# A change to a kernel

A Trainium2 kernel in Tile for eight cores. Each change is traced through the code before it is run; then its result is given, and at the end why.

## The reference

~~~python
import numpy as np
import jax
import jax.numpy as jnp
def _softmax(x, axis=-1):
    return jax.nn.softmax(x, axis=axis)
def _gelu(x):
    return jax.nn.gelu(x, approximate=True)
def _silu(x):
    return jax.nn.silu(x)
def _sigmoid(x):
    return jax.nn.sigmoid(x)
def _layernorm(x, axis=-1, eps=1e-05):
    m = jnp.mean(x, axis=axis, keepdims=True)
    v = jnp.var(x, axis=axis, keepdims=True)
    return (x - m) / jnp.sqrt(v + eps)
def _scatter_add(tgt, idx, src, axis=0):
    return tgt.at[idx].add(src)
def _segment_sum(src, seg, n):
    return jax.ops.segment_sum(src, seg, n)
kernel_name = 'mk_seq_preln_d1_jaxref_r8_780300'
def setup_float32(seed: int=0):
    np.random.seed(seed)
    _w = jnp.asarray
    def _L0_attn_setup():
        import jax, jax.numpy as jnp
        import numpy as np
        NUM_HEADS = 16
        def _l2_normalize_complex(z):
            n = jnp.sqrt(jnp.sum(jnp.abs(z) ** 2, axis=-1, keepdims=True))
            return z / n
        key = jax.random.key(0)
        k1, k2, k3, k4 = jax.random.split(key, 4)
        B, S, D = (4, 512, 256)
        scale = 1.0 / np.sqrt(D)
        return {'x': jax.random.normal(k1, (B, S, D), dtype=jnp.float32), 'W_q': jax.random.normal(k2, (D, D), dtype=jnp.float32) * scale, 'W_kv': jax.random.normal(k3, (D, D), dtype=jnp.float32) * scale, 'W_o': jax.random.normal(k4, (D, D), dtype=jnp.float32) * scale}
    _L0_attn_in = _L0_attn_setup()
    def _L0_ffn_setup():
        import jax, jax.numpy as jnp
        import numpy as np
        B_, S, D = (2, 256, 256)
        F_ = 1024
        R = 16
        H = 16
        HD = D // H
        MOD_SCALE = 0.1
        EPS = 1e-06
        def _rmsnorm(x, w):
            v = jnp.mean(x * x, axis=-1, keepdims=True)
            return x * jax.lax.rsqrt(v + EPS) * w
        def _attention(x, Wq, Wk, Wv, Wo):
            b, s, d = x.shape
            q = (x @ Wq.T).reshape(b, s, H, HD)
            k = (x @ Wk.T).reshape(b, s, H, HD)
            v = (x @ Wv.T).reshape(b, s, H, HD)
            scores = jnp.einsum('bqhd,bkhd->bhqk', q, k) / np.sqrt(HD).astype(np.float32)
            causal = jnp.tril(jnp.ones((s, s), bool))
            scores = jnp.where(causal, scores, jnp.finfo(scores.dtype).min)
            probs = jax.nn.softmax(scores, axis=-1)
            out = jnp.einsum('bhqk,bkhd->bqhd', probs, v).reshape(b, s, d)
            return out @ Wo.T
        key = jax.random.key(0)
        ks = jax.random.split(key, 12)
        sd = 0.02
        return {'hidden_states': jax.random.normal(ks[0], (B_, S, D), jnp.float32), 'ln1_w': jnp.ones((D,), jnp.float32), 'ln2_w': jnp.ones((D,), jnp.float32), 'Wq': jax.random.normal(ks[1], (D, D), jnp.float32) * sd, 'Wk': jax.random.normal(ks[2], (D, D), jnp.float32) * sd, 'Wv': jax.random.normal(ks[3], (D, D), jnp.float32) * sd, 'Wo': jax.random.normal(ks[4], (D, D), jnp.float32) * sd, 'A': jax.random.normal(ks[5], (D, R), jnp.float32) * (0.01 / np.sqrt(D)), 'B': jax.random.normal(ks[6], (R, F_), jnp.float32) * (0.01 / np.sqrt(R)), 'W_in_base': jax.random.normal(ks[7], (F_, D), jnp.float32) * sd, 'W_up_base': jax.random.normal(ks[8], (F_, D), jnp.float32) * sd, 'W_down': jax.random.normal(ks[9], (D, F_), jnp.float32) * sd}
    _L0_ffn_in = _L0_ffn_setup()
    _d = {'L0_attn_x': _L0_attn_in['x'], 'L0_attn_W_q': _L0_attn_in['W_q'], 'L0_attn_W_kv': _L0_attn_in['W_kv'], 'L0_attn_W_o': _L0_attn_in['W_o'], 'L0_ffn_ln1_w': _L0_ffn_in['ln1_w'], 'L0_ffn_ln2_w': _L0_ffn_in['ln2_w'], 'L0_ffn_Wq': _L0_ffn_in['Wq'], 'L0_ffn_Wk': _L0_ffn_in['Wk'], 'L0_ffn_Wv': _L0_ffn_in['Wv'], 'L0_ffn_Wo': _L0_ffn_in['Wo'], 'L0_ffn_A': _L0_ffn_in['A'], 'L0_ffn_B': _L0_ffn_in['B'], 'L0_ffn_W_in_base': _L0_ffn_in['W_in_base'], 'L0_ffn_W_up_base': _L0_ffn_in['W_up_base'], 'L0_ffn_W_down': _L0_ffn_in['W_down']}
    _x0 = _d['L0_attn_x']
    _d['L0_attn_x'] = jax.random.normal(jax.random.fold_in(jax.random.key(0), 1), (1, 1024, 256), dtype=_x0.dtype)
    del _x0
    return _d
def reference_float32(L0_attn_x, L0_attn_W_q, L0_attn_W_kv, L0_attn_W_o, L0_ffn_ln1_w, L0_ffn_ln2_w, L0_ffn_Wq, L0_ffn_Wk, L0_ffn_Wv, L0_ffn_Wo, L0_ffn_A, L0_ffn_B, L0_ffn_W_in_base, L0_ffn_W_up_base, L0_ffn_W_down):
    def _L0_attn_ref(x, W_q, W_kv, W_o):
        import jax, jax.numpy as jnp
        import numpy as np
        NUM_HEADS = 16
        def _l2_normalize_complex(z):
            n = jnp.sqrt(jnp.sum(jnp.abs(z) ** 2, axis=-1, keepdims=True))
            return z / n
        B, S, D = x.shape
        H = NUM_HEADS
        hd = D // H
        q = (x @ W_q.T).reshape(B, S, H, hd)
        kv = (x @ W_kv.T).reshape(B, S, H, hd)
        qf = jnp.fft.fft(q, axis=-1)
        kvf = jnp.fft.fft(kv, axis=-1)
        qf = _l2_normalize_complex(qf)
        kvf = _l2_normalize_complex(kvf)
        kvf = jnp.cumsum(kvf, axis=1)
        qv = qf * kvf
        values_hat = jnp.fft.ifft(qv, axis=-1).real.astype(x.dtype)
        values_hat = values_hat.reshape(B, S, D)
        return values_hat @ W_o.T
    def _L0_ffn_ref(hidden_states, ln1_w, ln2_w, Wq, Wk, Wv, Wo, A, B, W_in_base, W_up_base, W_down):
        import jax, jax.numpy as jnp
        import numpy as np
        B_, S, D = (2, 256, 256)
        F_ = 1024
        R = 16
        H = 16
        HD = D // H
        MOD_SCALE = 0.1
        EPS = 1e-06
        def _rmsnorm(x, w):
            v = jnp.mean(x * x, axis=-1, keepdims=True)
            return x * jax.lax.rsqrt(v + EPS) * w
        def _attention(x, Wq, Wk, Wv, Wo):
            b, s, d = x.shape
            q = (x @ Wq.T).reshape(b, s, H, HD)
            k = (x @ Wk.T).reshape(b, s, H, HD)
            v = (x @ Wv.T).reshape(b, s, H, HD)
            scores = jnp.einsum('bqhd,bkhd->bhqk', q, k) / np.sqrt(HD).astype(np.float32)
            causal = jnp.tril(jnp.ones((s, s), bool))
            scores = jnp.where(causal, scores, jnp.finfo(scores.dtype).min)
            probs = jax.nn.softmax(scores, axis=-1)
            out = jnp.einsum('bhqk,bkhd->bqhd', probs, v).reshape(b, s, d)
            return out @ Wo.T
        residual = hidden_states
        x = _rmsnorm(hidden_states, ln1_w)
        attn = _attention(x, Wq, Wk, Wv, Wo)
        mod = MOD_SCALE * jnp.tanh(attn @ A)
        h = _rmsnorm(residual, ln2_w)
        gate_pre = h @ W_in_base.T + mod * (h @ A) @ B
        gate = jax.nn.silu(gate_pre)
        up = h @ W_up_base.T
        mlp_out = gate * up @ W_down.T
        return residual + mlp_out
    x = L0_attn_x
    x = x + _L0_attn_ref(_layernorm(x, axis=-1), L0_attn_W_q, L0_attn_W_kv, L0_attn_W_o)
    x = x + _L0_ffn_ref(_layernorm(x, axis=-1), L0_ffn_ln1_w, L0_ffn_ln2_w, L0_ffn_Wq, L0_ffn_Wk, L0_ffn_Wv, L0_ffn_Wo, L0_ffn_A, L0_ffn_B, L0_ffn_W_in_base, L0_ffn_W_up_base, L0_ffn_W_down)
    return x
_drawn_inputs = setup_float32
def setup_float32(seed=0):
    import zlib
    import numpy as np
    out = dict(_drawn_inputs(seed))
    spreads = {'L0_ffn_ln1_w': (1.0, 0.6), 'L0_ffn_ln2_w': (1.0, 0.6)}
    factors = {'L0_ffn_Wq': 64.0,
     'L0_ffn_Wk': 64.0,
     'L0_ffn_Wv': 64.0,
     'L0_ffn_Wo': 64.0,
     'L0_ffn_A': 64.0,
     'L0_ffn_B': 64.0,
     'L0_ffn_W_in_base': 3.098,
     'L0_ffn_W_up_base': 3.048,
     'L0_ffn_W_down': 3.063}
    for name, (base, spread) in spreads.items():
        noise = np.random.default_rng([zlib.crc32(name.encode()), seed]).standard_normal(out[name].shape)
        drawn = base * np.exp(spread * noise) if base else spread * noise
        out[name] = jnp.asarray(drawn.astype(out[name].dtype))
    for name, factor in factors.items():
        out[name] = (out[name] * factor).astype(out[name].dtype)
    return out
def setup_inputs():
    return {k: jnp.asarray(v).astype(jnp.bfloat16) for k, v in setup_float32(0).items()}
def reference(**inputs):
    out = reference_float32(**{k: v.astype(jnp.float32) for k, v in inputs.items()})
    return jax.tree.map(lambda v: v.astype(jnp.bfloat16), out)
~~~

## The kernel

This version passes the check below.

~~~python
import numpy as np
import ml_dtypes
from concourse import mybir
import concourse.bass as bass
from concourse.replica_groups import CoreAddress, get_dma_mask_from_physical, logical_to_physical_core_id
AF = mybir.ActivationFunctionType
AL = mybir.AluOpType
AX = mybir.AxisListType
BF = mybir.dt.bfloat16
F32 = mybir.dt.float32
EN = mybir.EngineType
NEG = -1.0e30
ONES2 = 1.0019378662109375
ALL8 = ("core_a", "core_b", "hbm")
PLAN = '''
N00*3 N01 N00 N01*2 N00 N01 N00 N01*2 N11 R00 N11 R01 N11*2 M01 R11 M00 N10 E00a N10*3 S000 S010 S000 S010 S000 S010
S000 S010 R10 S000 S010 S000 S010 S000 S010 N20 X000 N20*3 X010 R20 M10 N21 E10a N21*3 S110 S101 S110 S101 S110 S101
R21 S110 S101 S111 S101*2 S111 N30 S111 X110 S111*3 P00 N30*3 X101 R30 M20 X111 S100 N31 S100*3 N31 E20a N31*2 X100
R31 S210 N40 S210*3 S211 N40 S211 N40*2 S211 X210 S211 S201 S211 S201*4 P01 P10 R40 X211 M30 N41 S200*3 E30a S200
N41*2 X201 N41 S311*2 R41 N50 S311*2 X200 N50*2 S300 N51 S300*3 N51 X311 N51 P21 P20 R50 X300 M40 N60 S310*3 N60
S310 N60 E40a S301 N61 S301*3 X310 N61*2 S400*4 P11 R60 X301 M50 X400 T00 S410 S401 S410 S401*2 S410*2 T01 E50d X401
X410 S411*3 M60 W00d S500 S510 S500 S510 S500 S510 E60a S500 S510 S500 S510 S500 S510 U10 X411 X500 P31 P41 S600
S610 S600 S610 S600 S610 S600 S610 S600 S610 P30 P40 U11 X600 n0 T10 T11 P51 P50 P61 W10a P60 U00 n1 U01 V10d V00a
'''.split()
def input_shard_spec():
    return {"L0_attn_x": (None, ALL8, None)}
def _constants():
    j = np.arange(8)
    d = np.arange(16)
    c = np.cos(2 * np.pi * np.outer(d, j) / 16)
    s = np.sin(2 * np.pi * np.outer(d, j) / 16)
    alt = (-1.0) ** d
    dre, dim = c / 4.0, -s / 4.0
    dim[:, 0] = alt / 4.0
    ga1, ga2, gb = c / 8.0, -c / 8.0, -s / 8.0
    ga1[:, 0] = 1.0 / 16
    ga2[:, 0] = alt / 16
    gb[:, 0] = 0.0
    e8 = np.eye(8)
    dft = np.concatenate([np.kron(e8, dre), np.kron(e8, dim)], 1)
    inv = np.concatenate([np.kron(e8, ga1), np.kron(e8, ga2), np.kron(e8, gb)], 1)
    w = np.array([1.0] + [2.0] * 7)
    ss = np.kron(np.eye(16), np.outer(w, np.ones(8)))
    ident = np.eye(128)
    i = np.arange(128)
    mask = np.where(i[None, :] <= i[:, None], 0.0, NEG)
    def halves(m):
        h = m.reshape(2, 64, 128).transpose(1, 0, 2).reshape(64, 256)
        return np.concatenate([h, h], 0)
    idh, mkh = halves(ident), halves(mask)
    for p in (63, 127):
        idh[p, 128:192], idh[p, 192:256] = 1.0, 0.0
        mkh[p, 192:256] = NEG
    bdm = (i[:, None] // 16 == np.arange(8)[None, :]).astype(float)
    crit = np.concatenate([dft, ident, ss], 1)
    rest = np.concatenate([inv, idh, mkh, bdm], 1)
    cen = np.concatenate([np.eye(256) - 1.0 / 256, np.full((256, 1), 1.0 / 256)], 1)
    sgn = np.concatenate([np.full((256,), -1.0), [1.0]])
    cen = np.concatenate([cen[:128], cen[128:], np.broadcast_to(sgn, (128, 257))], 1)
    before = (np.arange(8)[None, :] < np.arange(8)[:, None]).astype(np.float32)
    before = np.ascontiguousarray(np.broadcast_to(before[:, None, :], (8, 128, 8)))
    return crit.astype(ml_dtypes.bfloat16), rest.astype(ml_dtypes.bfloat16), cen.astype(ml_dtypes.bfloat16), before
def kernel(tc, ins, outs):
    nc = tc.nc
    out = outs[0]
    crit_np, rest_np, cen_np, before_np = _constants()
    crit_d = nc.inline_tensor(crit_np, name="c_crit")
    rest_d = nc.inline_tensor(rest_np, name="c_rest")
    cen_d = nc.inline_tensor(cen_np, name="c_cen")
    before_d = nc.inline_tensor(before_np, name="c_before")
    groups = [list(range(8))]
    mm = nc.tensor.matmul
    with tc.sbuf_pool(name="sb", bufs=1) as sb, tc.psum_pool(name="ps", bufs=1) as ps:
        uid = [0]
        def psum(tag, shape, dt=F32):
            uid[0] += 1
            return ps.tile(shape, dt, name=f"{tag}{uid[0]}", tag=tag, bufs={"nat": 2, "st": 3, "o": 1}[tag])
        def act(o, i, func, **kw):
            nc.scalar.activation(out=o, in_=i, func=func, **kw)
        def evac(eng, o, i):
            if eng == "a":
                act(o, i, AF.Copy)
            else:
                nc.vector.tensor_copy(out=o, in_=i)
        def sbt(name, shape, dt=BF):
            return sb.tile(shape, dt, name=name)
        x_sb = sbt("x_sb", [128, 256])
        crit = sbt("crit", [128, 384])
        rest = sbt("rest", [128, 712])
        cen = sbt("cen", [128, 771])
        wq1 = sbt("wq1", [128, 2, 256])
        wkv1 = sbt("wkv1", [128, 2, 256])
        wo1 = sbt("wo1", [128, 2, 256])
        before = sbt("before", [128, 8], F32)
        lnw = sbt("lnw", [128, 4])
        lnf = sbt("lnf", [128, 4], F32)
        wqk = sbt("wqk", [128, 4, 256])
        wv = sbt("wv", [128, 2, 256])
        woa = sbt("woa", [128, 2, 256])
        amat = sbt("amat", [128, 2, 16])
        bmat = sbt("bmat", [16, 1024])
        win = sbt("win", [128, 8, 256])
        wup = sbt("wup", [128, 8, 256])
        wdn = sbt("wdn", [128, 2, 1024])
        tot_all = sbt("tot_all", [128, 8, 2], F32)
        qk = sbt("qk", [128, 2, 8, 128])
        vall = sbt("vall", [128, 8, 34])
        mod_all = sbt("mod_all", [128, 8, 16])
        out_all = sbt("out_all", [128, 8, 256])
        wz = sbt("wz", [128, 128])
        eps = sbt("eps", [128, 2], F32)
        ones = sbt("ones", [128, 128], F32)
        mxt = [sbt(f"mxt{i}", [128, 3, 128]) for i in range(3)]
        dft, ident, ssw = crit[:, 0:128], crit[:, 128:256], crit[:, 256:384]
        inv = rest[:, 0:192]
        idh = rest[:, 192:448].rearrange("p (a b) -> p a b", a=2)
        mkh = rest[:, 448:704].rearrange("p (a b) -> p a b", a=2)
        bdm = rest[:, 704:712]
        order = tc.manual_schedule(engines={EN.PE, EN.Activation, EN.DVE, EN.Pool, EN.SP})
        coll = tc.collective(
            replica_groups=groups,
            shared_outs=[tot_all[:], qk[:], vall[:], mod_all[:], out_all[:]],
            sems=7,
        )
        with order:
            nc.scalar.preload_act_table_set("natural_log_exp_and_others")
            nc.sync.dma_start(out=x_sb[:], in_=ins["L0_attn_x"][0, :, :])
            nc.sync.dma_start(out=crit[:], in_=crit_d[:, :])
            nc.sync.dma_start(out=wkv1[:], in_=ins["L0_attn_W_kv"][:, :].rearrange("(b p) i -> p b i", p=128))
            nc.sync.dma_start(out=wq1[:], in_=ins["L0_attn_W_q"][:, :].rearrange("(b p) i -> p b i", p=128))
            nc.sync.dma_start(out=wo1[:], in_=ins["L0_attn_W_o"][:, :].rearrange("(b p) i -> p b i", p=128))
            nc.sync.dma_start(out=cen[:], in_=cen_d[:, :])
            nc.sync.dma_start(out=rest[:], in_=rest_d[:, :])
            nc.vector.memset(wz[:].bitcast(F32), 0.0)
            nc.vector.memset(eps[:, 0:1], 1e-5)
            nc.vector.memset(eps[:, 1:2], 1e-11)
            nc.vector.memset(qk[:, 0].rearrange("p a b -> p (a b)").bitcast(F32), 0.0)
            nc.gpsimd.memset(qk[:, 1].rearrange("p a b -> p (a b)").bitcast(F32), ONES2)
            nc.gpsimd.memset(vall[:].rearrange("p a b -> p (a b)").bitcast(F32), ONES2)
            for t in mxt:
                nc.gpsimd.memset(t[:].rearrange("p a b -> p (a b)").bitcast(F32), 0.0)
            nc.vector.memset(ones[:], 1.0)
            for n, key in enumerate(("L0_ffn_Wq", "L0_ffn_Wk")):
                nc.sync.dma_start(out=wqk[:, 2 * n:2 * n + 2, :], in_=ins[key][:, :].rearrange("(b p) i -> p b i", p=128))
            nc.sync.dma_start(out=wv[:], in_=ins["L0_ffn_Wv"][:, :].rearrange("(b p) i -> p b i", p=128))
            nc.sync.dma_start(out=woa[:], in_=ins["L0_ffn_Wo"][:, :].rearrange("(b p) i -> p b i", p=128))
            pid = nc.sync.partition_id()
            nc.sync.dma_start(out=before[:], in_=before_d[bass.ds(pid, 1), :, :].rearrange("a p r -> (a p) r"))
            src = ins["L0_ffn_W_in_base"][:, :].rearrange("(b p) i -> p b i", p=128)
            for h in range(2):
                nc.sync.dma_start(out=win[:, 2 * h:2 * h + 2, :], in_=src[:, 2 * h:2 * h + 2, :])
            nc.gpsimd.dma_start(out=amat[:], in_=ins["L0_ffn_A"][:, :].rearrange("(b p) i -> p b i", p=128))
            with nc.allow_non_contiguous_dma(reason="small strided parameter loads"):
                nc.gpsimd.dma_start(out=lnw[:, 0:2], in_=ins["L0_ffn_ln1_w"][:].rearrange("(b p) -> p b", p=128))
                nc.gpsimd.dma_start(out=lnw[:, 2:4], in_=ins["L0_ffn_ln2_w"][:].rearrange("(b p) -> p b", p=128))
        with coll as cc, tc.manual_schedule(engines={EN.PE, EN.Activation, EN.DVE, EN.Pool, EN.SP}):
            st6 = sbt("st6", [128, 6], F32)
            mv = sbt("mv", [128, 2], F32)
            rs = sbt("rs", [128, 1], F32)
            xl = sbt("xl", [128, 256])
            nc.vector.bn_stats(out=st6[:], in_=x_sb[:])
            nc.vector.bn_aggr(out=mv[:], in_=st6[:])
            act(rs[:], mv[:, 1:2], AF.Ln, bias=eps[:, 0:1])
            act(rs[:], rs[:], AF.Exp, scale=-0.5)
            nc.vector.tensor_scalar(out=xl[:], in0=x_sb[:], scalar1=mv[:, 0:1], scalar2=rs[:], op0=AL.subtract, op1=AL.mult)
            dmean = sbt("dmean", [128, 2, 128])
            nc.gpsimd.tensor_scalar(out=dmean[:, 0], in0=ident, scalar1=mv[:, 0:1], scalar2=None, op0=AL.mult)
            dm32 = sbt("dm32", [128, 128], F32)
            nc.gpsimd.tensor_scalar(out=dm32[:], in0=ident, scalar1=mv[:, 0:1], scalar2=None, op0=AL.mult)
            nc.gpsimd.tensor_tensor(out=dmean[:, 1], in0=dm32[:], in1=dmean[:, 0], op=AL.subtract)
            wf = sbt("wf", [128, 2, 2, 2, 128])
            xt = sbt("xt", [128, 2, 128])
            ob = psum("o", [128, 512])
            def warm(n, dst=None):
                d = psum("st", [128, 128])[:] if dst is None else dst
                for _ in range(n):
                    mm(d, lhsT=wz[:], rhs=wz[:], start=True, stop=True)
            def fold(n, w):
                for ib in range(2):
                    p = psum("st", [128, 2, 128])
                    for o in range(2):
                        mm(p[:, :, 64 * o:64 * o + 64], lhsT=w[:, o, ib * 128:(ib + 1) * 128],
                           rhs=dft.rearrange("p (c f) -> p c f", c=2), start=True, stop=True)
                    evac("ad"[ib], wf[:, n, ib], p[:])
            def spectra(n):
                p = psum("nat", [128, 2, 128])[:]
                for c in range(2):
                    for ib in range(2):
                        mm(p[:, c, :], lhsT=wf[:, n, ib, c, :], rhs=xt[:, ib, :], start=ib == 0, stop=ib == 1)
                sq = sbt(f"sq{n}", [128, 2, 128])
                act(sq[:], p, AF.Square)
                return p, sq
            def norms(n, sq):
                s_p = psum("st", [128, 128])
                for c in range(2):
                    mm(s_p[:], lhsT=ssw, rhs=sq[:, c], start=c == 0, stop=c == 1)
                r = sbt(f"rn{n}", [128, 128], F32)
                act(r[:], s_p[:], AF.Ln)
                act(r[:], r[:], AF.Exp, scale=-0.5)
                return r
            warm(22)
            fold(0, wkv1)
            xt_p = psum("nat", [128, 2, 128], BF)
            for b in range(2):
                nc.tensor.transpose(xt_p[:, b, :], xl[:, b * 128:(b + 1) * 128], ident)
            nc.vector.tensor_copy(out=xt[:], in_=xt_p[:])
            fold(1, wq1)
            spk, sqk = spectra(0)
            spq, sqq = spectra(1)
            wot = sbt("wot", [128, 2, 257])
            def wotr(vb):
                p = psum("st", [128, 257])
                for o in range(2):
                    mm(p[:], lhsT=wo1[:, o, vb * 128:(vb + 1) * 128], rhs=cen[:, 257 * o:257 * o + 257], start=o == 0, stop=o == 1)
                nc.vector.tensor_copy(out=wot[:, vb], in_=p[:])
            wotr(0)
            rk = norms(0, sqk)
            wotr(1)
            wof = sbt("wof", [128, 3, 257])
            def wofold(m):
                p = psum("st", [128, 257])
                for vb in range(2):
                    mm(p[64 * vb:64 * vb + 64, :], lhsT=inv[:, 64 * m:64 * m + 64], rhs=wot[:, vb, :], start=True, stop=True)
                return p
            rq = norms(1, sqq)
            kn = sbt("kn", [128, 2, 128], F32)
            tot = sbt("tot", [128, 2], F32)
            for c in range(2):
                nc.vector.tensor_tensor_reduce(out=kn[:, c, :], in0=spk[:, c, :], in1=rk[:], scale=1.0, scalar=0.0,
                                               op0=AL.mult, op1=AL.add, accum_out=tot[:, c:c + 1])
            cc.remote_dma_broadcast_einops(tot_all[:], tot[:], remote_sem=cc.sems[0], repeat="R p c -> S p R c")
            cc.wait_inc(cc.sems[0], 16, acquire=[tot_all[:]])
            nc.gpsimd.tensor_copy(out=lnf[:], in_=lnw[:])
            nc.gpsimd.dma_start(out=bmat[:], in_=ins["L0_ffn_B"][:, :])
            nc.vector.memset(win[0:1, 4, 0:1], 0.0)
            src = ins["L0_ffn_W_in_base"][:, :].rearrange("(b p) i -> p b i", p=128)
            for h in range(2, 4):
                nc.sync.dma_start(out=win[:, 2 * h:2 * h + 2, :], in_=src[:, 2 * h:2 * h + 2, :])
            src = ins["L0_ffn_W_up_base"][:, :].rearrange("(b p) i -> p b i", p=128)
            for h in range(4):
                nc.sync.dma_start(out=wup[:, 2 * h:2 * h + 2, :], in_=src[:, 2 * h:2 * h + 2, :])
            src = ins["L0_ffn_W_down"][:, :].rearrange("(b p) i -> p b i", p=128)
            for b in range(2):
                for h in range(2):
                    nc.sync.dma_start(out=wdn[:, b, 512 * h:512 * h + 512], in_=src[:, b, 512 * h:512 * h + 512])
            w0 = wofold(0)
            act(wof[:, 0], w0[:], AF.Copy)
            w1 = wofold(1)
            act(wof[:, 1], w1[:], AF.Copy)
            w2 = wofold(2)
            act(wof[:, 2], w2[:], AF.Copy)
            x1_p = ob[:, 0:257]
            for z in range(2):
                mm(x1_p, lhsT=dmean[:, z], rhs=cen[:, 514:771], start=z == 0, stop=False)
            mm(x1_p[:, 0:256], lhsT=ident, rhs=x_sb[:], start=False, stop=False)
            qn = sbt("qn", [128, 2, 128], F32)
            kc = sbt("kc", [128, 2, 128], F32)
            def scan(c):
                nc.vector.tensor_tensor_scan(out=kc[:, c, :], data0=ones[:], data1=kn[:, c, :], initial=0.0, op0=AL.mult, op1=AL.add)
            scan(0)
            nc.vector.tensor_tensor(out=qn[:], in0=spq, in1=rq[:, None, :].to_broadcast([128, 2, 128]), op=AL.mult)
            scan(1)
            m_p = psum("st", [128, 2, 16])
            for vb in range(2):
                for o in range(2):
                    mm(m_p[:, vb, :], lhsT=woa[:, o, vb * 128:(vb + 1) * 128], rhs=amat[:, o, :], start=o == 0, stop=o == 1)
            m_sb = sbt("m_sb", [128, 2, 16])
            act(m_sb[:], m_p[:], AF.Copy)
            bd = sbt("bd", [128, 2, 8, 16])
            for vb in range(2):
                nc.gpsimd.tensor_tensor(out=bd[:, vb], in0=m_sb[:, vb:vb + 1, :].to_broadcast([128, 8, 16]),
                                        in1=bdm[:, :, None].to_broadcast([128, 8, 16]), op=AL.mult)
            wqkt = sbt("wqkt", [128, 2, 2, 2, 128])
            for n in range(2):
                tp = psum("st", [128, 2, 256], BF)
                for ib in range(2):
                    for vb in range(2):
                        nc.tensor.transpose(tp[:, ib, vb * 128:(vb + 1) * 128], wqk[:, 2 * n + vb, ib * 128:(ib + 1) * 128], ident)
                for ib in range(2):
                    evac("a", wqkt[:, n, ib].rearrange("p b (s d) -> p b s d", s=8), tp[:, ib].rearrange("p (s b d) -> p b s d", s=8, b=2))
            wint = sbt("wint", [128, 2, 1024])
            wupt = sbt("wupt", [128, 2, 1024])
            wdnt = sbt("wdnt", [128, 8, 256])
            def wtr(dst, src, ib, hf, eng, tag="st", at=0):
                tp = psum(tag, [128, 4, 128], BF) if isinstance(tag, str) else tag[:, 4 * at:4 * at + 4]
                for f in range(4):
                    nc.tensor.transpose(tp[:, f, :], src[:, 4 * hf + f, ib * 128:(ib + 1) * 128], ident)
                pair = dst[:, ib, 512 * hf:512 * hf + 512].rearrange("p (f c) -> p f c", f=4), tp[:, 0:4]
                if eng:
                    evac(eng, *pair)
                return pair
            w10 = wtr(wint, win, 1, 0, None)
            pm = sbt("pm", [128, 2, 8], F32)
            pref = sbt("pref", [128, 2], F32)
            for c in range(2):
                nc.vector.tensor_tensor_reduce(out=pm[:, c, :], in0=tot_all[:, :, c], in1=before[:], scale=1.0, scalar=0.0,
                                               op0=AL.mult, op1=AL.add, accum_out=pref[:, c:c + 1])
            pr = sbt("pr", [128, 2, 2, 128])
            for c in range(2):
                nc.vector.scalar_tensor_tensor(out=pr[:, c], in0=kc[:, c:c + 1, :].to_broadcast([128, 2, 128]), scalar=pref[:, c:c + 1],
                                               in1=qn[:], op0=AL.add, op1=AL.mult)
            evac("d", *w10)
            terms = [(0, 0, 0), (0, 1, 2), (1, 0, 2), (1, 1, 1)]
            for n, (kcix, qix, m) in enumerate(terms):
                mm(x1_p, lhsT=pr[:, kcix, qix, :], rhs=wof[:, m, :], start=False, stop=n == 3)
            rs2 = sbt("rs2", [128, 3], F32)
            junk = sbt("junk", [128, 256])
            act(junk[:], x1_p[:, 0:256], AF.Square, accum_out=rs2[:, 2:3])
            act(rs2[:, 0:1], rs2[:, 2:3], AF.Ln, scale=(1.0 + 1e-6) / 256, bias=eps[:, 1:2])
            act(rs2[:, 0:1], rs2[:, 0:1], AF.Exp, scale=-0.5)
            wtr(wint, win, 0, 0, "d")
            wvt_p = psum("st", [128, 2, 256])
            for ib in range(2):
                for vb in range(2):
                    mm(wvt_p[:, ib, vb * 128:(vb + 1) * 128], lhsT=wv[:, vb, ib * 128:(ib + 1) * 128],
                       rhs=bd[:, vb].rearrange("p h c -> p (h c)"), start=True, stop=True)
            wvt = sbt("wvt", [128, 2, 256])
            act(wvt[:], wvt_p[:], AF.Copy)
            wtr(wint, win, 0, 1, "a")
            tw = psum("nat", [128, 8, 128], BF)
            wa = [wtr(wint, win, 1, 1, None, tw, 0), wtr(wupt, wup, 0, 0, None, tw, 1)]
            for w in wa:
                evac("a", *w)
            u = sbt("u", [128, 256])
            ut1 = sbt("ut1", [128, 2, 128])
            ut2 = sbt("ut2", [128, 2, 128])
            ut_p = []
            for b in range(2):
                sl = slice(b * 128, (b + 1) * 128)
                nc.vector.tensor_scalar(out=u[:, sl], in0=x1_p[:, sl], scalar1=rs2[:, 0:1], scalar2=None, op0=AL.mult)
                ut_p.append(psum("st", [128, 128], BF))
                nc.tensor.transpose(ut_p[b][:], u[:, sl], ident)
            for b in range(2):
                nc.vector.tensor_scalar(out=ut1[:, b], in0=ut_p[b][:], scalar1=lnf[:, b:b + 1], scalar2=None, op0=AL.mult)
            qk_s = [sbt(f"qk_s{b}", [128, 2, 128]) for b in range(2)]
            qk_p = [psum(t, [128, 2, 128]) for t in ("nat", "st")]
            for ib in range(2):
                for b in range(2):
                    for n in range(2):
                        mm(qk_p[b][:, n, :], lhsT=wqkt[:, n, ib, b, :], rhs=ut1[:, ib, :], start=ib == 0 and n == 0, stop=ib == 1 and n == 1)
            for b in range(2):
                evac("da"[b], qk_s[b][:], qk_p[b][:])
            v_p = psum("nat", [128, 256])
            for ib in range(2):
                mm(v_p[:], lhsT=ut1[:, ib, :], rhs=wvt[:, ib, :], start=ib == 0, stop=ib == 1)
            v_s = sbt("v_s", [128, 256])
            act(v_s[:], v_p[:], AF.Copy)
            for b in range(2):
                nc.vector.tensor_scalar(out=ut2[:, b], in0=ut_p[b][:], scalar1=lnf[:, 2 + b:3 + b], scalar2=None, op0=AL.mult)
            tw = psum("nat", [128, 8, 128], BF)
            wd = [wtr(wupt, wup, 1, hf, None, tw, hf) for hf in range(2)]
            for w in wd:
                evac("d", *w)
            for b in range(2):
                cc.remote_dma_broadcast_einops(qk[64 * b:64 * b + 16], qk_s[b][:], remote_sem=cc.sems[1], rearrange="R (S d) g t -> S d g R t")
            cc.remote_dma_broadcast_einops(vall[:, :, 1:33], v_s[:], remote_sem=cc.sems[2], rearrange="R t (S f) -> S t R f")
            cc.wait_inc(cc.sems[1], 32, acquire=[qk[:]])
            cc.wait_inc(cc.sems[2], 16, acquire=[vall[:]])
            act(rs2[:, 1:2], rs2[:, 2:3], AF.Ln, scale=1.0 / 256, bias=eps[:, 0:1])
            act(rs2[:, 1:2], rs2[:, 1:2], AF.Exp, scale=-0.5)
            r1 = sbt("r1", [128, 2], F32)
            nc.gpsimd.tensor_scalar(out=r1[:, 0:1], in0=rs2[:, 1:2], scalar1=1.0, scalar2=None, op0=AL.add)
            nc.vector.tensor_copy(out=r1[:, 1:2], in_=x1_p[:, 256:257])
            res = sbt("res", [128, 256], F32)
            wtr(wupt, wup, 0, 1, "a")
            act(res[:], x1_p[:, 0:256], AF.Identity, scale=r1[:, 0:1], bias=r1[:, 1:2])
            res2 = sbt("res2", [128, 2, 256])
            nc.gpsimd.tensor_copy(out=res2[:, 0], in_=res[:])
            nc.gpsimd.tensor_tensor(out=res2[:, 1], in0=res[:], in1=res2[:, 0], op=AL.subtract)
            units = ((0, 1), (7,), (6,), (5,), (4,), (3,), (2,))
            blocks = [[(j, qt, kt) for j, qt in enumerate(un) for kt in range(qt + 1)] for un in units]
            o_f = ob[:, 0:272].rearrange("p (q c) -> p q c", q=8)
            pt = [sbt(f"pt{i}", [128, 2, 8, 128]) for i in range(3)]
            qm = [sbt(f"qm{i}", [128, 3, 128]) for i in range(3)]
            pts, qms = {}, {}
            od = ob[:, 384:512]
            SPLIT = ()
            def rows(h):
                return slice(64 * h, 64 * h + 64)
            def diag(p, r, c, natural):
                ops = []
                for z in range(2):
                    k = slice(64 * z, 64 * z + 64)
                    w, x = (idh[r, z, :], mkh[r, z, k]) if natural else (mkh[r, z, :], idh[r, z, k])
                    ops.append(lambda z=z, w=w, x=x: mm(p[:, c + 64 * z:c + 64 * z + 64], lhsT=w, rhs=x, start=False, stop=z == 1))
                return ops
            def fill(i, h, p):
                r = rows(h)
                ops, red, c = [], [], 0
                for j, qt in enumerate(units[i]):
                    nk, base, k = qt + 1, c, 0
                    while k < nk:
                        n = min(nk - k, 4 - (c // 128) % 4)
                        ops.append(lambda c=c, n=n, k=k, qt=qt, nk=nk: mm(
                            p[:, c:c + 128 * n], lhsT=qk[r, 0, qt, :], rhs=qk[r, 1, k:k + n, :], start=True, stop=k + n != nk))
                        c += 128 * n
                        k += n
                    ops += diag(p, r, c - 128, True)
                    red.append((j, base, c))
                return ops, red
            def scores(i, h, bl, p):
                r = rows(h)
                ops = []
                for s, (j, qt, kt) in enumerate(bl):
                    ops.append(lambda s=s, j=j, qt=qt, kt=kt: mm(p[:, 128 * s:128 * s + 128], lhsT=qk[r, 1, kt, :], rhs=qm[i % 3][r, j, :], start=True, stop=kt != qt))
                    if kt == qt:
                        ops += diag(p, r, 128 * s, False)
                return ops
            joint = (0, 5, 6)
            todo, tiles, reds = {}, {}, {}
            def step_N(i, h):
                key = ("N", i, h)
                if key not in todo:
                    if i in joint:
                        if ("n", i) not in tiles:
                            tiles["n", i] = psum("nat", [128, 2, 512])
                        p = tiles["n", i][:, h]
                    else:
                        p = tiles["n", i, h] = psum("nat", [128, 1024])
                    todo[key], reds[i] = fill(i, h, p)
                todo[key].pop(0)()
            def step_R(i, k):
                for j, c0, c1 in reds[i]:
                    if i not in joint:
                        nc.vector.tensor_reduce(out=mxt[i % 3][:, j, 32 + 64 * k:33 + 64 * k], in_=tiles["n", i, k][:, c0:c1], axis=AX.X, op=AL.max, negate=True)
                    elif j == k:
                        nc.vector.tensor_reduce(out=mxt[i % 3][:, j, 32:128:64], in_=tiles["n", i][:, :, c0:c1], axis=AX.X, op=AL.max, negate=True)
            def step_M(i, k):
                un = units[i]
                if i in SPLIT:
                    r = rows(k)
                    for w, x in ((mxt[i % 3][:, 0, r], ident), (ident[:, r], qk[:, 0, un[0], :])):
                        mm(od[r, :], lhsT=w, rhs=x, start=x is ident, stop=x is not ident)
                    return
                if ("m", i) not in tiles:
                    tiles["m", i] = od.rearrange("p (a b) -> p a b", a=1) if len(un) == 1 else psum("st", [128, 4, 128])
                p, j = tiles["m", i], len(un) - 1 - k
                mm(p[:, j], lhsT=mxt[i % 3][:, j, :], rhs=ident, start=True, stop=False)
                mm(p[:, j], lhsT=ident, rhs=qk[:, 0, un[j], :], start=False, stop=True)
            def step_E(i, k, eng):
                if i in SPLIT:
                    evac(eng, qm[i % 3][rows(k), 0, :], od[rows(k), :])
                else:
                    n = len(units[i])
                    evac(eng, qm[i % 3][:, 0:n], tiles["m", i][:, 0:n])
            def step_S(i, h, half):
                key = ("S", i, h, half)
                if key not in todo:
                    if i in joint and i:
                        if ("s", i) not in tiles:
                            tiles["s", i] = psum("nat", [128, 2, 4, 128])
                        todo[key] = scores(i, h, blocks[i], tiles["s", i][:, h].rearrange("p s q -> p (s q)"))
                    else:
                        p = tiles[i, h, half] = psum("st", [128, 512])
                        todo[key] = scores(i, h, blocks[i][4 * half:4 * half + 4], p)
                todo[key].pop(0)()
            def step_X(i, h, half):
                if i in joint and i:
                    n = len(blocks[i])
                    act(pt[i % 3][:, :, 0:n, :], tiles["s", i][:, :, 0:n], AF.Exp, scale=0.25)
                else:
                    n = len(blocks[i][4 * half:4 * half + 4])
                    act(pt[i % 3][:, h, 4 * half:4 * half + n, :], tiles[i, h, half][:].rearrange("p (s q) -> p s q", s=4)[:, 0:n], AF.Exp, scale=0.25)
            def step_P(i, h):
                if units[i][0] in (2, 3) and "last" not in tiles:
                    tiles["last"] = psum("st", [128, 2, 34])
                for s, (j, qt, kt) in enumerate(blocks[i]):
                    o = tiles["last"][:, qt - 2] if qt in (2, 3) else o_f[:, qt - 2 * (qt > 3)]
                    mm(o[:, 17 * h:17 * h + 17], lhsT=pt[i % 3][:, h, s, :], rhs=vall[:, kt, 17 * h:17 * h + 17], start=kt == 0, stop=kt == qt)
            ups = sbt("ups", [128, 8, 128])
            def proj(d, w, hf, stop, fbs=range(4)):
                for fb in fbs:
                    for ib in range(2):
                        c = 512 * hf + 128 * fb
                        mm(d[:, fb, :], lhsT=w[:, ib, c:c + 128], rhs=ut2[:, ib, :],
                           start=fb == 0 and ib == 0, stop=stop and fb == 3 and ib == 1)
            def step_U(hf, k):
                if k == 0:
                    tiles["u", hf] = psum("st", [128, 4, 128])
                proj(tiles["u", hf], wupt, hf, True, range(2 * k, 2 * k + 2))
            def step_V(hf, _, eng):
                evac(eng, ups[:, 4 * hf:4 * hf + 4], tiles["u", hf][:])
            def step_T(q, k):
                if k == 0:
                    tiles["t", q] = psum("nat", [128, 4, 256], BF)
                for f in range(2 * k, 2 * k + 2):
                    for o in range(2):
                        fb = 4 * q + f
                        nc.tensor.transpose(tiles["t", q][:, f, o * 128:(o + 1) * 128], wdn[:, o, fb * 128:(fb + 1) * 128], ident)
            def step_W(q, _, eng):
                evac(eng, wdnt[:, 4 * q:4 * q + 4, :], tiles["t", q][:])
            gate = []
            def GATE(hf):
                gate.append(psum("st", [128, 4, 128]))
                proj(gate[hf], wint, hf, False)
            rl = sbt("rl", [128, 8, 2], F32)
            on = sbt("on", [128, 8, 2, 16], F32)
            md = sbt("md", [128, 8, 16])
            def norm(o, q0, q1, parts):
                nc.vector.reciprocal(out=rl[:, q0:q1], in_=o[:, :, 0:34:33])
                nc.vector.tensor_tensor(out=on[:, q0:q1], in0=o[:, :, 1:33].rearrange("p q (h c) -> p q h c", h=2),
                                        in1=rl[:, q0:q1, :, None].to_broadcast([128, q1 - q0, 2, 16]), op=AL.mult)
                for d, p0, p1 in parts:
                    nc.vector.tensor_tensor(out=md[:, d:d + p1 - p0], in0=on[:, p0:p1, 0], in1=on[:, p0:p1, 1], op=AL.add)
            def step_n(k):
                if k == 0:
                    norm(o_f[:, 0:6], 0, 6, ((0, 0, 2), (4, 2, 6)))
                else:
                    norm(tiles["last"], 6, 8, ((2, 6, 8),))
            steps = dict(N=step_N, R=step_R, M=step_M, E=step_E, S=step_S, X=step_X, P=step_P, U=step_U, V=step_V, T=step_T, W=step_W, n=step_n)
            for word in PLAN:
                word, _, times = word.partition("*")
                for _ in range(int(times or 1)):
                    steps[word[0]](*(int(c) if c.isdigit() else c for c in word[1:]))
            nc.scalar.preload_act_table_set("silu_and_others")
            cc.remote_dma_broadcast_einops(mod_all[:], md[:], remote_sem=cc.sems[3], rearrange="R p S c -> S p R c")
            cc.wait_inc(cc.sems[3], 16, acquire=[mod_all[:]])
            GATE(0)
            GATE(1)
            ha_p = psum("nat", [16, 128])
            for ib in range(2):
                mm(ha_p[:], lhsT=amat[:, ib, :], rhs=ut2[:, ib, :], start=ib == 0, stop=ib == 1)
            hat = sbt("hat", [16, 128], F32)
            nc.vector.tensor_scalar(out=hat[:], in0=ha_p[:], scalar1=0.1, scalar2=None, op0=AL.mult)
            mod_p = psum("nat", [16, 2, 512])
            for r in range(8):
                for z in range(2):
                    k = slice(64 * z, 64 * z + 64)
                    mm(mod_p[:, z, 0:64], lhsT=mod_all[k, r, :], rhs=ident[k, k], start=r == 0, stop=r == 7)
            th = sbt("th", [16, 2, 64], F32)
            act(th[:], mod_p[:, :, 0:64], AF.Tanh)
            warm(6, od)
            m2 = sbt("m2", [16, 128])
            nc.vector.tensor_tensor(out=m2[:], in0=th[:].rearrange("p a b -> p (a b)"), in1=hat[:], op=AL.mult)
            gs = sbt("gs", [128, 8, 128])
            gu = sbt("gu", [128, 8, 128])
            y_p = ob[:, 0:256]
            for fb in range(8):
                mm(gate[fb // 4][:, fb % 4, :], lhsT=bmat[:, fb * 128:(fb + 1) * 128], rhs=m2[:], start=False, stop=fb % 4 == 3)
            warm(4, od)
            for z in range(2):
                mm(y_p, lhsT=ident, rhs=res2[:, z], start=z == 0, stop=False)
            for k in range(4):
                sl = slice(2 * k, 2 * k + 2)
                act(gs[:, sl], gate[k // 2][:, 2 * (k % 2):2 * (k % 2) + 2], AF.Silu)
                nc.vector.tensor_tensor(out=gu[:, sl], in0=gs[:, sl], in1=ups[:, sl], op=AL.mult)
                for fb in range(2 * k, 2 * k + 2):
                    mm(y_p, lhsT=gu[:, fb, :], rhs=wdnt[:, fb, :], start=False, stop=fb == 7)
            y = sbt("y", [128, 256])
            act(y[:], y_p, AF.Copy)
            parts = ((1, 3), (3, 6), (6, 8))
            for arm in tc.SwitchCoreId([EN.Pool, EN.SP]):
                rank = arm.logical % 8
                me = logical_to_physical_core_id(arm.logical, arm.node_id_4)
                root = logical_to_physical_core_id(arm.logical - rank, arm.node_id_4)
                dst = CoreAddress.from_physical(root)
                mask = get_dma_mask_from_physical(me, root)
                if rank == 0:
                    rows8 = out[0, :, :].rearrange("(r p) f -> p r f", r=8, p=128)
                    nc.sync.dma_start(out=rows8[:, 0, :], in_=y[:])
                    for n, (r0, r1) in enumerate(parts):
                        total = 0
                        for r in range(r0, r1):
                            src = logical_to_physical_core_id(arm.logical + r, arm.node_id_4)
                            total += bin(get_dma_mask_from_physical(src, root)).count("1")
                        cc.wait_inc(cc.sems[4 + n], total, acquire=[out_all[:, r0:r1, :]])
                        nc.sync.dma_start(out=rows8[:, r0:r1, :], in_=out_all[:, r0:r1, :])
                else:
                    part = next(n for n, (r0, r1) in enumerate(parts) if r0 <= rank < r1)
                    cc.remote_dma(out_all[:, rank, :], y[:], remote_sem=cc.sems[4 + part], pid=dst.pnc, routing_id=dst.rid, dma_engine_mask=mask)
~~~

## The check

Each version is built for the chip and then run in the instruction-level simulator with its race detector on. The run must end, and the outputs must be finite and agree with the reference within bounds. A version can fail by a data race, a semaphore race, a deadlock, NaN or inf, wrong values, a read of memory that it has not written, or a refusal by the build. The simulator fills memory that was never written with NaN and refuses most reads of bytes that still belong to an earlier tile. Tile gives a tile its slot at its first write; tiles of one tag take their slots in the order in which the code first writes them, while other ready work may be reordered; a deadlock over slots is found when the kernel is built.

## Change 1, to the kernel above

~~~diff
--- before.py
+++ after.py
@@ -13,14 +13,15 @@
 ONES2 = 1.0019378662109375
 ALL8 = ("core_a", "core_b", "hbm")
 PLAN = '''
-N00*3 N01 N00 N01*2 N00 N01 N00 N01*2 N11 R00 N11 R01 N11*2 M01 R11 M00 N10 E00a N10*3 S000 S010 S000 S010 S000 S010
-S000 S010 R10 S000 S010 S000 S010 S000 S010 N20 X000 N20*3 X010 R20 M10 N21 E10a N21*3 S110 S101 S110 S101 S110 S101
-R21 S110 S101 S111 S101*2 S111 N30 S111 X110 S111*3 P00 N30*3 X101 R30 M20 X111 S100 N31 S100*3 N31 E20a N31*2 X100
-R31 S210 N40 S210*3 S211 N40 S211 N40*2 S211 X210 S211 S201 S211 S201*4 P01 P10 R40 X211 M30 N41 S200*3 E30a S200
-N41*2 X201 N41 S311*2 R41 N50 S311*2 X200 N50*2 S300 N51 S300*3 N51 X311 N51 P21 P20 R50 X300 M40 N60 S310*3 N60
-S310 N60 E40a S301 N61 S301*3 X310 N61*2 S400*4 P11 R60 X301 M50 X400 T00 S410 S401 S410 S401*2 S410*2 T01 E50d X401
-X410 S411*3 M60 W00d S500 S510 S500 S510 S500 S510 E60a S500 S510 S500 S510 S500 S510 U10 X411 X500 P31 P41 S600
-S610 S600 S610 S600 S610 S600 S610 S600 S610 P30 P40 U11 X600 n0 T10 T11 P51 P50 P61 W10a P60 U00 n1 U01 V10d V00a
+N00*4 N01*3 N00 N01 N00 N01*2 N11 R00 N11 R01 N11*2 R11 N10*4 M01 M00 R10 M11 E00a N20 E11a S010 N20 S010*4 N20*2
+S010*2 S111 S000 S111 S000*2 S111 S000 R20 X010 S111 S000 S111 S000 S111 S000 N21 X000 N21*3 P01 X111 M10 R21 P00
+M20 N30 S110*3 E10a S110 E20a N30*3 X110 S101*3 R30 S101*2 N31 S101 S100*3 X101 S100 N31*3 M21 S200 R31 S200*2 E21a
+S200 X100 N40 S210*2 N40 S210 N40 S210 N40 P11 X200 R40 M30 N41 S201*2 X210 S201*3 N41*2 E30d N41 S211 X201 S211*2
+N50 R41 S211*2 S311 N50 S311 N50 X211 S311*2 N51 S301*4 N51*2 X311 P20 R50 X301 M40 S310 N60 S310*2 E40a S310 N60*2
+S300 N61 S300*2 X310 S300 N61*2 S400*4 P10 R60 X300 P31 P21 X400 M50 P30 S401 S410 S401 S410 S401 S410 E50a S410
+S411 X401 S411*2 S500 S510 S500 S510 X410 S500 S510 S500 S510 S500 S510 S500 S510 M60 X411 U10 X500 E60d U11 S600
+S610 S600 S610 S600 S610 V10d S600 S610 S600 S610 P40 X600 P41 P51 T10 n0 P50 T11 P60 P61 U00 W10a n1 U01 T00 T01
+V00d W00d
 '''.split()
 def input_shard_spec():
     return {"L0_attn_x": (None, ALL8, None)}
@@ -374,7 +375,7 @@
             qm = [sbt(f"qm{i}", [128, 3, 128]) for i in range(3)]
             pts, qms = {}, {}
             od = ob[:, 384:512]
-            SPLIT = ()
+            SPLIT = (1, 2)
             def rows(h):
                 return slice(64 * h, 64 * h + 64)
             def diag(p, r, c, natural):
~~~

### Trace

1. Hunks.
 - PLAN: every word from N00 to the last W is reordered. It touches tags "nat" (2 slots of two banks), "st" (3 slots of one bank), the "o" bank, and `mxt`, `qm`, `pt` by `i % 3`. New words: M11, E11a, M21, E21a.
 - `SPLIT = (1, 2)`: units 1 (query tile 7) and 2 (query tile 6) take the other branch in `step_M` and `step_E`, on `od = ob[:, 384:512]`, one half of the partitions per word.

2. Counts for N. Unit 0 has 3 + 3 operations per head; the plan gives N00 4+1+1 = 6 and N01 3+1+2 = 6, both before R00. Units 1 to 4 need two fills and two diagonals, 4 each: N11 is 1+1+2, N10 is 4, N20 is 1+1+2, N21 is 1+3. N30, N31, N40 and N41 also reach 4. Units 5 and 6 need 3 each: N50 1+1+1, N51 1+2, N60 1+2, N61 1+2. Each R follows the last operation it needs, and no `todo` list is popped empty.

3. Counts for S. Unit 0 has blocks (0,0,0), (1,1,0), (1,1,1), so 3+1+3 = 7: S010 is 1+4+2, S000 is 1+2+1+1+1+1. Unit 1, half 1, holds kt 4 to 7 with one diagonal pair, 6: S111 occurs six times, S101 3+2+1. S110 is 3+1, S100 3+1, S200 1+2+1. S400 is 4 and S411 is 1+2. These agree with the lists.

4. Can "st" deadlock? Order of first writes: m0, S010, S111, S000, S110, S101, S100, S200, S210, S201, S211, S311, S301, S310, S300, S400, S401, S410, S411, U1, last, U0, then the gates. Each tile needs one of the tiles that hold the three slots to be read out. S000 needs E00a, already passed; S110 needs X010; S200 needs X110; S211 needs X200; S400 needs X301; U1 needs X401; U0 needs X411; the gates need V10d and n1. Every one stands earlier in the plan, so no cycle arises.

5. "nat": n0, n11, n10, n20, n21, n30, n31, n40, n41, n5, n6, s5, s6, t1, t0. N10 needs R00 and R01, N20 needs R11, N30 needs R20, N50 needs R40, N60 needs R41, S500 needs R50, S600 needs R60, T10 needs X500, T00 needs X600. All come first.

6. Is the split matmul legal and complete? In `for w, x in ((mxt[i % 3][:, 0, r], ident), (ident[:, r], qk[:, 0, un[0], :]))` the stationary operand has 64 columns, so the output is partitions 0..63 or 64..127, each starting on a quadrant. `start=x is ident` is True for the first and False for the second, because the tuple holds that same object. For k=0, column 32 of `mxt` carries minus the maximum; for k=1, column 96. Both lie inside their `r`.

7. Does `start=True` on `od` destroy a sum in the same bank? The Trainium skill's PSUM page says `first_mm` clears bits, not data, over the bank and written quadrants. `step_P` emits each kt 0..qt group whole within one word, and the two M matmuls are adjacent. No group in `ob` is open at an M word, so nothing is lost.

8. Now the life of `od`, by halves. Upper half: M11 writes 64..127, E11a copies them to `qm[1][64:128, 0]`, and much later M21 writes and E21a copies. That half is sound, and S111 and S110 read `qm[1][64:128]` after E11a.

9. Lower half, in plan order: `... X111 M10 R21 P00` then `M20 N30 S110*3 E10a S110 E20a`. M10 writes `od[0:64]` with `mxt[1]` and `qk[:, 0, 7, :]`. M20 then has i=2, k=0, `r = slice(0, 64)`, and writes the same `od[rows(0), :]` with `mxt[2]` and `qk[:, 0, 6, :]`, its first matmul `start=True`. Only afterwards does E10a run `evac(eng, qm[i % 3][rows(k), 0, :], od[rows(k), :])`. Does another place keep the M10 result? `od` is one fixed slice of the single "o" tile, and no E10 word stands between M10 and M20.

10. So the dependency tracker sees write, write, read, read in program order and orders all of them: no race and no stale-slot read. The bytes E10a copies into `qm[1][0:64]` are query tile 6 with tile 6's maxima. E20a copies the same bytes into `qm[2][0:64]`, which is right for unit 2. Unit 1, head 0, is wrong.

11. What follows numerically? S101 and S100 compute keys 0..7 against `qm[1][0:64]`. The mask is added only at kt = 7. A tile-6 query's maximum covers only keys up to its own position, so keys later in tile 6 and in tile 7 may exceed it.
 Sizes: `Wq` and `Wk` entries have spread 0.02·64 = 1.28; the normalised input times `ln1_w` has rms about 1.43; over 256 inputs q and k have spread near 29. Sixteen products give about 3400, and `scale=0.25` leaves about 840. The typical gap near the top of some 900 keys is over 200.
 An unmasked later key therefore exceeds the stored maximum by more than 89 in a noticeable share of rows, and 128 rows on each of eight cores are computed. `AF.Exp` then overflows to inf in `pt[1]`.

12. Downstream: P10 multiplies inf by values of both signs and by the ones column. The denominator is inf, its `reciprocal` is 0, and inf·0 in `norm` gives NaN in `on`, hence in `md`, `mod_all`, tanh, the gate and the output.

13. Remaining places. `mxt[1]` is rewritten by R40 after M10 and M11, `mxt[2]` by R50 after M20 and M21, `mxt[0]` by R30 after M00 and M01. `pt[1]` is rewritten by X400 after P11 and P10, `pt[2]` by X500 after P20 and P21. E30d precedes M40, E40a precedes M50, E50a precedes M60, and E21a precedes M30. All close.

14. Weighing: one fault, certain on every schedule, since the dependency tracker orders these accesses in program order: M20 overwrites `od[0:64]` before E10a reads it. No race, deadlock or illegal operand appears in front of it. Unit 1's head 0 uses the wrong queries with maxima that do not bound its scores, so exp should overflow, and inf or NaN is the expected first failure. Finite wrong values are the alternative, should the overflow not be met.

Verdict before the run: it produces NaN or inf (chance of passing: 3 in 100).

### Result

The version produced NaN or inf.

~~~text
concourse.bass_interp.WorkerFailure: Worker process crashed during simulation: 1 (exit code 1), 2 (exit code 1), 3 (exit code 1), 4 (exit code 1), 5 (exit code 1), 6 (exit code 1), 8 (exit code 1)
Worker 1 raised bass_rust.NonfiniteError: dt.float32@st43_553_set:[[512, 128], [1, 512]]_acted has 15 nonfinite elements, 0.02288818359375%
(The other workers' errors are in this exception's `raised`, and on stderr.)
~~~

## Trying a fix

Step 9 found it: `M20` precedes `E10a`. The message fits: 15 nonfinite elements of 128·512 make 0.02288818359375%, in an "st" tile that an activation wrote, likely unit 1, head 0's exp. `st43_553_set` cannot be matched exactly. A repair must evacuate `od[0:64]` before `M20`.

~~~diff
--- before.py
+++ after.py
@@ -16,5 +16,5 @@
 N00*4 N01*3 N00 N01 N00 N01*2 N11 R00 N11 R01 N11*2 R11 N10*4 M01 M00 R10 M11 E00a N20 E11a S010 N20 S010*4 N20*2
 S010*2 S111 S000 S111 S000*2 S111 S000 R20 X010 S111 S000 S111 S000 S111 S000 N21 X000 N21*3 P01 X111 M10 R21 P00
-M20 N30 S110*3 E10a S110 E20a N30*3 X110 S101*3 R30 S101*2 N31 S101 S100*3 X101 S100 N31*3 M21 S200 R31 S200*2 E21a
+E10a M20 N30 S110*4 E20a N30*3 X110 S101*3 R30 S101*2 N31 S101 S100*3 X101 S100 N31*3 M21 S200 R31 S200*2 E21a
 S200 X100 N40 S210*2 N40 S210 N40 S210 N40 P11 X200 R40 M30 N41 S201*2 X210 S201*3 N41*2 E30d N41 S211 X201 S211*2
 N50 R41 S211*2 S311 N50 S311 N50 X211 S311*2 N51 S301*4 N51*2 X311 P20 R50 X301 M40 S310 N60 S310*2 E40a S310 N60*2
~~~

`E10a` now reads tile 7's queries and maxima after `M10` and before `M20`, so unit 1 stays bounded; `E20a` still reads `M20`. All word counts, including four of S110, and all first-write orders stay as they were. The copy needs only `M10`, so the tensor engine's wait at `M20` closes no cycle. The remaining risk is a second fault hidden by the early overflow; the other slice lifetimes and the `mxt`, `qm` and `pt` reuses recount cleanly. Chance of passing: 93 in 100.

The patched version passed the check.

The run confirms the cure, though not on a chip: `E10a` precedes `M20`, and `SPLIT = (1, 2)` with its words remains. Only `M20`'s place ahead of that copy is given up. Three corrections: "cannot be matched exactly" is false, since counting the `psum` calls gives number 43 to S101's tile, read by X101; "that an activation wrote" is false, since matmuls write that tile and the activation of X101 reads it and writes `pt[1]`; "needs only `M10`" is too, since `P00` writes the same bank in between and Tile serialises two engines there.

## Why change 1 failed

The rule comes from the code: `od` is one fixed slice with no second slot, so each half must be read out before its next writer, and Tile keeps whatever program order the plan gives. In the original kernel `SPLIT = ()` left the split branch unreached, and every M on `od` was followed by its own E.

On a chip the harm is real, not run: the ordered instructions copy the same wrong queries, so the attention of query tile 7, head 0 is wrong whether or not exp overflows.

The trace in hindsight. The forecast was right, and by the true cause: step 9 decided it, with steps 10 and 11 carrying it to the exp. The message confirms step 11's place and settles the doubt left in step 14 whether the overflow would be met. Step 12's path to NaN was not reached, because the run stopped at the exp. The patched version passed with the E word moved and nothing else changed in effect.

Step 1 is incomplete: "New words: M11, E11a, M21, E21a" leaves out `E30d`, `E50a`, `E60d` and `V00d`, which stood as `E30a`, `E50d`, `E60a` and `V00a`. The counts in steps 2 and 3 and the slot orders in steps 4 and 5 recount as stated. Step 11's share of rows was an estimate.

To carry over. When a reordered plan writes one fixed buffer more than once, whole or by parts, list per part every writer and reader in program order, and check that each result is read for the last time before the next writer of its bytes; tracked dependencies do not catch a wrong order.
